# A change to a kernel

A Trainium2 kernel in raw Bass. Each change is traced through the code before it is run; then its result is given, and at the end why.

## The kernel

This version passes the check below. Parts that the changes do not touch are left out, as marked.

~~~python
from contextlib import ExitStack
import numpy as np
import concourse.bass as bass
from concourse import mybir
F32 = mybir.dt.float32
BF16 = mybir.dt.bfloat16
U32 = mybir.dt.uint32
ALU = mybir.AluOpType
ACT = mybir.ActivationFunctionType
AX_X = mybir.AxisListType.X
ds = bass.ds
B, IMG, TXT, D = 128, 224, 32, 64
GRID = 8
NTOK = GRID * GRID + TXT
P = 128
G = 4
NG = B // G
GC = G * D
FC = (G // 2) * NTOK
# ... lines 20 to 22 left out
NX = 64
SLOT = 128
NBLK = 2 * B * NTOK // SLOT + NX
# ... lines 26 to 35 stand in the diff
    eng.wait_ge(sem, value)
def grouped(eng, n, *stages, unroll=2):
    lmax = max(lag for lag, _ in stages)
    lo = -(-(lmax + 2) // unroll) * unroll
    def step(t, first, last):
        for lag, stage in stages:
            if isinstance(t, int) and not first <= t - lag < last:
                continue
            stage(t - lag, (t - lag) % unroll)
    for t in range(lo):
        step(t, 0, n)
    with eng.Fori(lo // unroll, n // unroll) as turn:
        for u in range(unroll):
            for lag, stage in stages:
                stage(turn * unroll + (u - lag), (u - lag) % unroll)
    for t in range(n, n + lmax):
        step(t, 0, n)
class Link:
    def __init__(self, eng, sem, g, per, at=0):
        self.eng, self.sem, self.base, self.per, self.n = eng, sem, g * per + at, per - at, 0
    def __call__(self, ins):
        self.n += 1
        assert self.n <= self.per
        ins.then_inc(self.sem, 1)
        self.eng.wait_ge(self.sem, self.base + self.n)
def build(nc, t_in, out):
    ctx = ExitStack()
    with ctx:
        def sb(name, shape, dt=F32):
            return ctx.enter_context(nc.sbuf_tensor(name, shape, dt))
        def sem(name):
            return ctx.enter_context(nc.semaphore(name))
        class Arena:
            def __init__(self, tile):
                self.tile, self.at = tile, 0
            def __call__(self, name, shape):
                n = int(np.prod(shape[1:]))
                t = self.tile[0:shape[0], self.at:self.at + n]
                self.at += n
                assert self.at <= self.tile.shape[1], name
                dims = " ".join(f"d{i}" for i in range(len(shape) - 1))
                sizes = {f"d{i}": v for i, v in enumerate(shape[1:])}
                return t if len(shape) == 2 else t.rearrange(f"p ({dims}) -> p {dims}", **sizes)
        PS = ctx.enter_context(nc.psum_tensor("PS", [P, 8, 512], F32))
# ... lines 80 to 82 left out
        H = sb("H", [NTOK, B * D])
        XR = sb("XR", [P, B * D])
        ident = sb("ident", [P, P])
        loads, late_loads, zeroed = [], [], []
        def weight(name, shape, *parts):
            w = sb(name, shape)
            for where, src in parts:
                loads.append((w[where], src))
            return w
# ... lines 92 to 94 left out
        every = slice(None)
# ... lines 96 to 162 left out
        def spread(v, reps, n):
            return bass.AP(v.tensor, v.offset, [[0, reps], [1, n]])
# ... lines 165 to 177 left out
        c_g1, c_b1, c_g2, c_b2, c_w, c_u = (both("c_" + n, t_in["L1_attn_" + n]) for n in
                                            ("g1", "b1", "g2", "b2", "spatial_decay", "spatial_first"))
        c_start = tabs("c_start", [P, FC])
        c_decay = tabs("c_decay", [P, FC])
        d_wr = diagonal("d_wr", t_in["L1_ffn_Wr"])
# ... lines 183 to 192 stand in the diff
        t0, ta, tb, tc, td = (Arena(arena) for _ in range(5))
        ximg = t0("ximg", [RB, 2, G, 2, IMG])
        Y1 = XR[0:RB, :].rearrange("p (c r n) -> p c r n", c=2, r=4)
# ... lines 196 to 199 left out
        ones = sb("ones", [1, P])
        mhalf = sb("mhalf", [P, 16])
        stat = sb("stat", [P, 2, 3, 8])
        rstd = sb("rstd", [P, 2, 8])
        xc = sb("xc", [P, 2, GC])
        sq = sb("sq", [P, 2, GC])
        xn = sb("xn", [P, 2, GC])
        xF = sb("xF", [P, 2, FC])
# ... lines 208 to 272 left out
        w1 = tc("w1", [P, FC])
        w2 = tc("w2", [P, FC])
        w3 = tc("w3", [P, FC])
        w4 = tc("w4", [P, FC])
        sy = tc("sy", [P, FC])
# ... lines 278 to 308 stand in the diff
        img_in = [sem("img_in0"), sem("img_in1")]
        const_set, mask_set = sem("const_set"), sem("mask_set")
        rows_done, rows_kept = sem("rows_done"), sem("rows_kept")
        cols_done, cols_kept = sem("cols_done"), sem("cols_kept")
        wrep_done, gsel_done = sem("wrep_done"), sem("gsel_done")
        tok_done, tok_kept = sem("tok_done"), sem("tok_kept")
        tokT_done, tokT_kept = sem("tokT_done"), sem("tokT_kept")
        hank_done, rope_chain, rope_set = sem("hank_done"), sem("rope_chain"), sem("rope_set")
        ln_chain = sem("ln_chain")
        ln_var, ln_rstd, ln_xn = sem("ln_var"), sem("ln_rstd"), sem("ln_xn")
        ln_xT, ln_xF = sem("ln_xT"), sem("ln_xF")
        a_proj, a_silu = sem("a_proj"), sem("a_silu")
        a_rope, a_kpart, a_ropec = sem("a_rope"), sem("a_kpart"), sem("a_ropec")
        a_qk_done, a_kern, a_kernc = sem("a_qk_done"), sem("a_kern"), sem("a_kernc")
        a_av, a_uo, a_wo_done, a_h = sem("a_av"), sem("a_uo"), sem("a_wo_done"), sem("a_h")
        (b_sx, b_sxF, b_vs, b_vx, b_pad, b_k, b_kk, b_q, b_qk, b_s, b_max, b_sub, b_exp, b_pt, b_ptk, b_av, b_avk, b_bt, b_den, b_o, b_om, b_oT, b_oF, b_gate, b_gd, b_ge, b_gs, b_m1, b_pw1, b_r1, b_hn, b_fxT, b_fxF, b_fc1, b_h1, b_fc2, b_y, b_yT, b_pw2, b_r2, b_fo, b_foT, b_foF, b_fg, b_wd, b_we, b_h, b_chain4, b_chain5) = map(sem, (
            "b_sx b_sxF b_vs b_vx b_pad b_k b_kk b_q b_qk b_s b_max b_sub b_exp b_pt b_ptk b_av b_avk b_bt b_den b_o b_om b_oT b_oF b_gate b_gd b_ge b_gs b_m1 b_pw1 b_r1 b_hn b_fxT b_fxF b_fc1 b_h1 b_fc2 b_y b_yT b_pw2 b_r2 b_fo b_foT b_foF b_fg b_wd b_we b_h b_chain4 b_chain5").split())
        (c_kv, c_kvS, c_chain, c_arg, c_exp, c_sy, c_wod, c_x1, c_x2, c_var2, c_rstd2, c_xn2, c_xT2, c_h2F, c_ff, c_krS, c_kkS, c_r2S, c_vfd, c_fc, c_h, tab_set) = map(sem, (
# ... lines 327 to 334 stand in the diff
        block = ctx.enter_context(nc.Block())
        x_img = t_in["x"].rearrange("(g i) o (c p) w -> g p (i o c) w", i=G, c=2)
        def bank(i, parts, cols):
            return PS[0:parts, i, 0:cols]
        def hgroup(g):
            return H[:, ds(g * GC, GC)]
        def ln_sums(eng, g, u, k):
            c = ln_chain
            c0 = k * NG * 5 + g * 5
            v = hgroup(g).rearrange("p (b d) -> p b d", d=D)
            s = stat[0:NTOK, u, 0, 0:G]
            m = stat[0:NTOK, u, 1, 0:G]
            xcg, sqg = xc[0:NTOK, u, :], sq[0:NTOK, u, :]
            eng.tensor_reduce(s, v, AX_X, ALU.add).then_inc(c, 1)
            eng.wait_ge(c, c0 + 1)
            eng.tensor_scalar(m, s, -1.0 / D, None, ALU.mult).then_inc(c, 1)
            eng.wait_ge(c, c0 + 2)
            eng.tensor_tensor(xcg.rearrange("p (b d) -> p b d", d=D), v,
                              m.unsqueeze(2).broadcast_to([NTOK, G, D]), ALU.add).then_inc(c, 1)
            eng.wait_ge(c, c0 + 3)
            eng.tensor_tensor(sqg, xcg, xcg, ALU.mult).then_inc(c, 1)
            eng.wait_ge(c, c0 + 4)
            eng.tensor_reduce(s, sqg.rearrange("p (b d) -> p b d", d=D), AX_X, ALU.add).then_inc(c, 1)
            eng.wait_ge(c, c0 + 5)
        @block.sync
# ... lines 360 to 366 stand in the diff
                         t_in["txt"].rearrange("b t d -> t b d")).then_inc(txt_in, 16)
            def load_images(g, u):
                wait(sp, rows_done, g - 1)
# ... lines 370 to 393 stand in the diff
                             H[:, c * CH * D:(c + 1) * CH * D].rearrange("p (b d) -> p b d", d=D)).then_inc(out_sem, 16)
            sp.wait_ge(out_sem, 16 * (B // CH))
        @block.tensor
        def _(pe):
# ... lines 398 to 448 left out
            def a_project(g, u):
# ... lines 450 to 459 left out
                for q in range(2):
                    mm = pe.matmul(PS[0:NTOK, V_, q * 256:(q + 1) * 256], xF[:, u, q * NTOK:(q + 1) * NTOK],
                                   a_wv[:, :, :].rearrange("p k e -> p (k e)"), start=False, stop=True,
                                   skip_group_check=True)
# ... lines 464 to 494 left out
            def to_features(src, dst_bank, rows=NTOK):
                for q in range(2):
                    mm = pe.transpose(PS[:, dst_bank, q * NTOK:(q + 1) * NTOK], src[:, q * P:(q + 1) * P],
                                      ident[0:NTOK, 0:NTOK])
                return mm
# ... lines 500 to 655 left out
            def c_transpose2(g, u):
                pe.wait_ge(c_xn2, g + 1)
                wait(pe, c_h2F, g)
                to_features(xn2[:, u, :], T2).then_inc(c_xT2, 1)
# ... lines 660 to 680 left out
            grouped(pe, NG, (1, c_transpose), (3, c_transpose2), (1, c_kvr), (3, c_mix), (2, c_out), (3, c_values))
            pe.wait_ge(c_h, NG)
# ... lines 683 to 721 stand in the diff
                wait(pe, e_h, g - 1)
                for k in range(EB):
                    mm = pe.matmul(PS[:, 2 + u % 2, k * SLOT:(k + 1) * SLOT], wx[0:D + 1, u, k, 0:NHX],
                                   xT[:, u % 2, k * SLOT:(k + 1) * SLOT], start=True, stop=True)
                mm.then_inc(e_up, 1)
            def e_output(g, u):
# ... lines 728 to 736 stand in the diff
        def _(act):
            act.wait_ge(weights_in, 16 * len(loads))
# ... lines 739 to 754 left out
            for k in range(B // 8):
                act.wait_ge(tokT_done, k + 1)
                act.activation(H[0:64, k * 512:(k + 1) * 512], bank(k % 2, 64, 512), ACT.Identity).then_inc(tokT_kept, 1)
            T_, B_, S_, U_, V_ = range(5)
            def a_features(g, u):
                act.wait_ge(ln_xT, g + 1)
                wait(act, a_proj, (g - 1) * 4)
                act.activation(xF[:, u, :], bank(T_, P, FC), ACT.Identity, bias=a_lnb[:, :],
                               scale=a_lnw[:, :]).then_inc(ln_xF, 1)
            def a_silus(g, u):
                wait(act, a_rope, g - 1)
                wait(act, a_uo, g - 1)
                for k, (bk, dst, bias) in enumerate(((B_, Bs, a_bb), (S_, Bw, a_bs), (U_, U, a_bu))):
                    act.wait_ge(a_proj, g * 4 + k + 1)
                    act.activation(dst[:, u, :], bank(bk, P, G * NTOK), ACT.Silu, bias=bias[:, :]).then_inc(a_silu, 1)
# ... lines 770 to 774 left out
            def copy_out(dst, src, **kw):
                return act.activation(dst, src, ACT.Identity, **kw)
# ... lines 777 to 849 left out
            act.wait_ge(tab_set, 3)
            T_, A_, R_, OO, T2, K0, K1, ZZ = range(8)
            def c_features(g, u):
                act.wait_ge(ln_xT, 2 * NG + g + 1)
                wait(act, c_kv, g - 1)
                act.activation(xF[:, u, :], bank(T_, P, FC), ACT.Identity, bias=c_b1[:, :], scale=c_g1[:, :]).then_inc(ln_xF, 1)
# ... lines 856 to 870 left out
            def c_relu2(g, u):
# ... lines 872 to 875 left out
                act.activation(r2S[:, :], PS[0:NTOK, ZZ, 0:GC], ACT.Tanh, scale=0.5).then_inc(c_r2S, 1)
                act.wait_ge(c_krS, g + 1)
                act.activation(kk2[:, :, :], kr[:, :, :], ACT.Square).then_inc(c_kkS, 1)
            grouped(act, NG, (1, c_features), (3, c_features2), (1, c_kvs), (3, c_relu2), (2, c_exps))
            act.wait_ge(c_h, NG)
# ... lines 881 to 908 stand in the diff
            pool.memset(mhalf[:, :], -0.5).then_inc(const_set, 1)
            pool.memset(Vx[:, :, :, :].rearrange("p a b c -> p (a b c)"), 0.0).then_inc(const_set, 1)
# ... lines 911 to 919 left out
            def a_power(g, u):
                pool.wait_ge(ln_var, g + 1)
                wait(pool, ln_xn, g - 1)
                pool.tensor_tensor(rstd[0:NTOK, u, 0:G], stat[0:NTOK, u, 2, 0:G], mhalf[0:NTOK, 0:G],
                                   ALU.pow).then_inc(ln_rstd, 1)
            def a_kparts(g, u):
                pool.wait_ge(a_silu, g * 4 + 2)
                wait(pool, a_rope, g - 1)
                for dst, src, tab in ((ka, Bs, rk[0]), (kb, Bw, rk[1])):
                    pool.tensor_tensor(dst[:, u, :].rearrange("p (b t) -> p b t", b=G),
                                       src[:, u, :].rearrange("p (b t) -> p b t", b=G),
                                       tab[:, :].unsqueeze(1).broadcast_to([P, G, NTOK]), ALU.mult).then_inc(a_kpart, 1)
            grouped(pool, NG, (0, a_power), (1, a_kparts))
            pool.wait_ge(a_h, NG)
            def b_power(g, u):
                pool.wait_ge(ln_var, NG + g + 1)
                wait(pool, ln_xn, NG + g - 1)
                pool.tensor_tensor(rstd[0:NTOK, u, 0:G], stat[0:NTOK, u, 2, 0:G], mhalf[0:NTOK, 0:G],
                                   ALU.pow).then_inc(ln_rstd, 1)
# ... lines 939 to 947 left out
            def b_weigh(g, u):
                pool.wait_ge(b_gs, g + 1)
                wait(pool, b_pw1, g)
                pool.tensor_tensor(M1[:, :].rearrange("p (m d) -> p m d", d=DH),
                                   OT[:, u, :, :].rearrange("p b (m d) -> p (b m) d", d=DH),
                                   gs[:, :].unsqueeze(2).broadcast_to([NTOK, G * NM, DH]), ALU.mult).then_inc(b_m1, 1)
            def b_pow1(g, u):
                pool.wait_ge(b_pw1, g + 1)
                pool.tensor_tensor(hst[:, 3, :], hst[:, 2, :], mhalf[0:NTOK, :], ALU.pow).then_inc(b_r1, 1)
            def b_pow2(g, u):
                pool.wait_ge(b_pw2, g + 1)
                pool.tensor_tensor(hst[:, 3, :], hst[:, 2, :], mhalf[0:NTOK, :], ALU.pow).then_inc(b_r2, 1)
# ... lines 960 to 962 left out
            def c_power(g, u):
                pool.wait_ge(ln_var, 2 * NG + g + 1)
                wait(pool, ln_xn, 2 * NG + g - 1)
                pool.tensor_tensor(rstd[0:NTOK, u, :], stat[0:NTOK, u, 2, :], mhalf[0:NTOK, 0:2 * G],
                                   ALU.pow).then_inc(ln_rstd, 1)
            def c_power2(g, u):
                pool.wait_ge(c_var2, g + 1)
                wait(pool, c_xn2, g - 1)
                pool.tensor_tensor(hst2[:, u, G:2 * G], hst2[:, u, 0:G], mhalf[0:NTOK, 0:G], ALU.pow).then_inc(c_rstd2, 1)
            grouped(pool, NG, (0, c_power), (2, c_power2))
            pool.wait_ge(c_h, NG)
# ... lines 974 to 999 stand in the diff
            n = 0
            for (w, b_), (ws, bs_), (t0, t1, t2) in (((a_qk[0], a_qk[1]), (a_qks[0], a_qks[1]), rq),
# ... lines 1002 to 1019 left out
            dve.wait_ge(tokT_kept, B // 8)
            dve.wait_ge(txt_in, 16)
            K_, O_, W_ = 5, 6, 7
            def a_ln(g, u):
                wait(dve, ln_rstd, g - 1)
                ln_sums(dve, g, u, 0)
                dve.tensor_scalar(stat[0:NTOK, u, 2, 0:G], stat[0:NTOK, u, 0, 0:G], (1 + EPS5) / D,
                                  EPS5 * EPS5, ALU.mult, ALU.add).then_inc(ln_var, 1)
            def a_norm(g, u):
                dve.wait_ge(ln_rstd, g + 1)
                wait(dve, ln_xT, g - 1)
# ... lines 1031 to 1221 left out
            def rows_of(t):
                return t.rearrange("p (b d) -> p b d", d=D)
            def c_ln(g, u):
                wait(dve, ln_rstd, 2 * NG + g - 1)
                ln_sums(dve, g, u, 2)
                s_ = stat[0:NTOK, u, 0, 0:G]
# ... lines 1228 to 1249 left out
            def c_wkv2(g, u):
# ... lines 1251 to 1264 left out
                dve.tensor_tensor(sy[:, :], w3[:, :], w2[:, :], ALU.mult).then_inc(c_sy, 1)
            def c_resid(g, u):
# ... lines 1267 to 1272 left out
                s_, m_ = hst2[:, u, 0:G], hst2[:, u, G:2 * G]
# ... lines 1274 to 1280 left out
                dve.tensor_scalar(s_, s_, 1.0 / D, EPS5, ALU.mult, ALU.add).then_inc(c_var2, 1)
            def c_norm2(g, u):
                dve.wait_ge(c_rstd2, g + 1)
                wait(dve, c_xT2, g - 1)
                dve.tensor_tensor(rows_of(xn2[:, u, :]), rows_of(hc2[:, u, :]),
                                  hst2[:, u, G:2 * G].unsqueeze(2).broadcast_to([NTOK, G, D]), ALU.mult).then_inc(c_xn2, 1)
            def c_end(g, u):
                dve.wait_ge(c_vfd, g + 1)
                link = Link(dve, c_fc, g, 3)
                link(dve.scalar_tensor_tensor(fT2[:, :], r2S[:, :], 1.0, PS[0:NTOK, ZZ, GC:2 * GC], ALU.add, ALU.mult))
                link(dve.scalar_tensor_tensor(fT2[:, :], fT2[:, :], 0.5, X2[:, u, :], ALU.mult, ALU.add))
                link(dve.tensor_tensor(hgroup(g), hgroup(g), fT2[:, :], ALU.add))
# ... lines 1293 to 1374 stand in the diff
                link(dve.tensor_tensor(rows_of(Y2g[:, t]), rows_of(Y2g[:, t]), gate[1], ALU.mult))
                link(dve.tensor_tensor(XR[0:NTOK, t], XR[0:NTOK, t], Y2g[:, t], ALU.add))
                dve.tensor_tensor(H[:, t], H[:, t], XR[0:NTOK, t], ALU.add).then_inc(d_comb, 1)
# ... lines 1378 to 1382 left out
def _constants():
# ... lines 1384 to 1396 left out
        sel[m, r, c] = 1
    half = E_ATT // 2
    inv = (10000.0 ** (-np.arange(half, dtype=np.float32) / np.float32(half))).astype(np.float32)
# ... lines 1400 to 1405 stand in the diff
    }
def kernel(**inputs):
# ... lines 1408 to 1410 left out
    arrays, t_in = {}, {}
# ... lines 1412 to 1414 left out
              "t_fc2_w": ("L0_ffn_fc2_w", (1, 0), (DH, DH)), "t_gate_w": ("L0_ffn_gate_w", (0, 2, 1), (NH, NE * DH, NE))}
    for name, (source, axes, shape) in turned.items():
        inputs[name] = np.ascontiguousarray(np.transpose(inputs[source], axes)).reshape(shape)
# ... lines 1418 to 1425 stand in the diff
        arrays[f"in_{name}_dram"] = a
        t_in[name] = nc.dram_tensor(f"in_{name}_dram", a.shape, mybir.dt.from_np(a.dtype), kind="ExternalInput").ap()
    out = nc.dram_tensor("out_0_dram", (B, NTOK, D), F32, kind="ExternalOutput").ap()
# ... lines 1429 to 1431 left out
~~~

## The check

Each version is built for the chip and then run in the instruction-level simulator with its race detector on. The run must end, and the outputs must be finite and agree with the reference within bounds. A version can fail by a data race, a semaphore race, a deadlock, NaN or inf, wrong values, a read of memory that it has not written, or a refusal by the build. The simulator fills memory that was never written with NaN and refuses most reads of bytes that still belong to an earlier tile. The race detector takes semaphore waits and drains, with what follows from them, as order. Queue order serves between TensorE's matmuls and transposes, except in the row-tile case below; on another engine it does not order a compute instruction's write after an earlier compute instruction's read, whatever the distance. It also counts as data races, when nothing orders them, two engines on one PSUM bank and 32-partition quadrant, reads included; two matmuls from different row tiles of one tiling mode into one bank and quadrant; and two Pool instructions in which different Q7 cores both read or both write the same 16 partitions, the cores being counted from each operand's start partition. A wait on an engine's compute instruction covers its earlier compute instructions. Most reads of SBUF or PSUM bytes last written under another tensor's name are refused, padding included.

## Change 1, to the kernel above

~~~diff
--- before.py
+++ after.py
@@ -26,10 +26,15 @@
 NHX = 128
 EB = 4
 CH = B // 4
+GD = 8
+NR = B // GD
+GDC = GD * D
+ROW = D + 1
+TRASH = 2 * B * NTOK
 NU = G * NH
 E_ATT = 128
 EPS5, EPS8 = 1e-5, 1e-8
-C_LINKS, D_LINKS = 14, 12
+C_LINKS = 14
 def wait(eng, sem, value):
     if isinstance(value, int) and value <= 0:
         return
@@ -183,10 +188,12 @@
         d_br = weight("d_br", [1, G, NX],
                       *[((every, b, every), t_in["L1_ffn_br"].rearrange("(o e) -> o e", o=1)) for b in range(G)])
         d_tri = weight("d_tri", [NTOK, NTOK], ((every, every), t_in["c_tri"][0:NTOK, 0:NTOK]))
-        d_trix = weight("d_trix", [NX, NX], ((every, every), t_in["c_tri"][0:NX, 0:NX]))
-        d_iota = weight("d_iota", [NTOK, NBLK], ((every, every), spread(t_in["c_iota"], NTOK, NBLK)))
+        d_iota = weight("d_iota", [P, NX], ((every, every), spread(t_in["c_iota"], P, NX)))
+        d_step = weight("d_step", [P, 9], ((every, every), t_in["c_step"]))
+        d_tokf = weight("d_tokf", [NTOK, B * 2], ((every, every), t_in["c_tok"]))
+        d_tok = sb("d_tok", [NTOK, NR, GD, 2], U32)
         d_trib = sb("d_trib", [NTOK, NTOK], BF16)
-        d_oneb = sb("d_oneb", [NTOK, 1], BF16)
+        d_oneb = sb("d_oneb", [NTOK, P], BF16)
         onesq = sb("onesq", [P, P])
         cmask = tabs("cmask", [NTOK, NE, NTOK // 2]).bitcast(BF16)
         identb = tabs("identb", [NTOK, NTOK // 2]).bitcast(BF16)
@@ -278,31 +285,43 @@
         fT = tc("fT", [NTOK, GC])
         def bf(name, n):
             return td(name, [NTOK, n // 2]).bitcast(BF16)
-        OH1, OH2, OHs = (bf(n, B * NX) for n in ("OH1", "OH2", "OHs"))
-        OD = td("OD", [NTOK, B * NX])
-        Lg = sb("Lg", [NTOK, 2, G, NX])
-        m8 = sb("m8", [NTOK, 2, G, 8])
-        i8 = sb("i8", [NTOK, 2, G, 8], U32)
+        OH = [bf(f"OH{u}", 2 * GD * NX) for u in range(2)]
+        OHs = [bf(f"OHs{u}", GD * NX) for u in range(2)]
+        dxc = td("dxc", [NTOK, 2, GDC])
+        dsq = td("dsq", [NTOK, GDC])
+        dxn = td("dxn", [NTOK, 2, GDC])
+        dxF = td("dxF", [P, 2, 2 * FC])
+        dst = td("dst", [NTOK, 2, 4, GD])
+        Lg = td("Lg", [NTOK, 2, GD, NX])
+        m8 = td("m8", [NTOK, 2, GD, 8])
+        i8 = td("i8", [NTOK, 2, GD, 8]).bitcast(U32)
+        TI = td("TI", [NTOK, 2, 2, GD])
+        slx = td("slx", [NTOK, GDC])
+        slg = td("slg", [NTOK, GDC])
+        slp = td("slp", [NTOK, 2, GDC])
+        TS_ = td("TS_", [NTOK, 2 * GD])
+        cc, cap, off = (td(n, [P, 2, NX]) for n in ("cc", "cap", "off"))
+        fill, offn, dif, capx, ccx = (td(n, [P, NX]) for n in ("fill", "offn", "dif", "capx", "ccx"))
+        over = td("over", [P, NX, 7])
+        nb = td("nb", [P, 2, NX + 1])
+        tab1, tab2, tabx = (td(n, [P, 2, NX]) for n in ("tab1", "tab2", "tabx"))
+        bex = td("bex", [P, 2])
+        SLu = sb("SLu", [NTOK, 2, 2, GD], U32)
         TV = sb("TV", [NTOK, 2, B])
-        TI = sb("TI", [NTOK, 2, B])
-        TS_ = sb("TS_", [NTOK, 2, B])
-        SLu = sb("SLu", [NTOK, 2, B], U32)
-        cnt = sb("cnt", [NX, 3, B])
-        cs = sb("cs", [NX, 8])
-        cmp = sb("cmp", [NX, NBLK])
-        blk = sb("blk", [1, NBLK])
         blku = sb("blku", [1, NBLK], U32)
+        XG = Arena(XR)("XG", [NTOK, 2, GD, 2, ROW])
         te = Arena(arena)
-        xb = te("xb", [P, 4, EB, D])
-        wx = te("wx", [P, 4, EB, NHX + D])
+        xb = te("xb", [P, 4, EB, ROW])
+        wx = te("wx", [P, 4, EB, NHX + 2 * D])
         xT = te("xT", [D + 1, 2, EB * SLOT])
         hT = te("hT", [P, 2, EB * SLOT])
         yb = te("yb", [P, 2, EB, D])
         Y2g = te("Y2g", [NTOK, B * D])
-        zt = sb("zt", [P, 1024])
+        zt = sb("zt", [P, 16, ROW])
+        ztf = sb("ztf", [P, 16])
         wpack = t_in["t_experts"]
-        XD = nc.dram_tensor("routed_rows", (NBLK * SLOT, D), F32, kind="Internal").ap()
-        YD = nc.dram_tensor("expert_rows", (NBLK * SLOT, D), F32, kind="Internal").ap()
+        XD = nc.dram_tensor("routed_rows", (NBLK * SLOT, ROW), F32, kind="Internal").ap()
+        YD = nc.dram_tensor("expert_rows", (TRASH + P, D), F32, kind="Internal").ap()
         weights_in = sem("weights_in")
         late_in, zeros_set = sem("late_in"), sem("zeros_set")
         txt_in = sem("txt_in")
@@ -327,8 +346,9 @@
             "c_kv c_kvS c_chain c_arg c_exp c_sy c_wod c_x1 c_x2 c_var2 c_rstd2 c_xn2 c_xT2 c_h2F c_ff c_krS c_kkS c_r2S c_vfd c_fc c_h tab_set").split())
         c_tab = sem("c_tab")
         out_sem = sem("out_sem")
-        (d_xr, d_lg, d_lgS, d_m8, d_i8, d_top, d_chain, d_diff, d_exp, d_oh, d_cnt, d_nblk, d_base, d_off, d_rank, d_rankS, d_slots, d_cmp, d_blkp, d_blk, zeros_out, scat, e_ones, e_xT, e_xTs, e_up, e_h, e_down, e_y, e_go, d_go, d_sum, d_comb) = map(sem, (
-            "d_xr d_lg d_lgS d_m8 d_i8 d_top d_chain d_diff d_exp d_oh d_cnt d_nblk d_base d_off d_rank d_rankS d_slots d_cmp d_blkp d_blk zeros_out scat e_ones e_xT e_xTs e_up e_h e_down e_y e_go d_go d_sum d_comb").split())
+        (d_lg, d_lgS, d_m8, d_i8, d_top, d_ohs, d_rank, d_book, d_cell, d_slots, d_rows, d_tokc, d_exp, d_diff, d_fin, d_blkp, d_blk, zt_set, zeros_out, e_ones, e_xT, e_xTs, e_up, e_h, e_down, e_y, go, d_comb) = map(sem, (
+            "d_lg d_lgS d_m8 d_i8 d_top d_ohs d_rank d_book d_cell d_slots d_rows d_tokc d_exp d_diff d_fin d_blkp d_blk zt_set zeros_out e_ones e_xT e_xTs e_up e_h e_down e_y go d_comb").split())
+        scat = [sem(f"scat{u}") for u in range(2)]
         e_in = [sem(f"e_in{u}") for u in range(4)]
         e_st = [sem(f"e_st{u}") for u in range(2)]
         gath = [sem(f"gath{c}") for c in range(4)]
@@ -360,7 +380,7 @@
         def _(sp):
             for dst, src in loads:
                 sp.dma_start(dst, src).then_inc(weights_in, 16)
-            sp.wait_ge(zeros_set, len(zeroed) + 1)
+            sp.wait_ge(zeros_set, len(zeroed))
             for dst, src in late_loads:
                 sp.dma_start(dst, src).then_inc(late_in, 16)
             sp.dma_start(H[GRID * GRID:NTOK, :].rearrange("p (b d) -> p b d", d=D),
@@ -370,24 +390,28 @@
                 sp.dma_start(ximg[:, u, :, :, :].rearrange("p i c w -> p (i c) w"),
                              x_img[ds(g, 1)].rearrange("o p n w -> p (o n) w")).then_inc(img_in[u], 16)
             grouped(sp, NG, (0, load_images))
-            sp.wait_ge(zeros_set, len(zeroed) + 1)
-            xd = XD.rearrange("(n p r) d -> n p (r d)", p=P, r=1024 // D)
+            sp.wait_ge(zt_set, 3)
+            xd = XD.rearrange("(n p r) d -> n p (r d)", p=P, r=16)
             for n in range(xd.shape[0]):
-                sp.dma_start(xd[n], zt[:, :]).then_inc(zeros_out, 16)
+                sp.dma_start(xd[n], zt[:, :, :].rearrange("p r d -> p (r d)")).then_inc(zeros_out, 16)
             def load_blocks(g, u):
-                wait(sp, e_down, g - 3)
+                wait(sp, e_st[u % 2], (g - 2 - u % 2) * 32)
                 sp.dma_start(xb[:, u, :, :], XD[ds(g * (EB * SLOT), EB * SLOT)].rearrange("(k p) d -> p k d", p=P)
                              ).then_inc(e_in[u], 16)
                 for k in range(EB):
                     e = sp.value_load(blku[0:1, ds(g * EB + k, 1)], min_val=0, max_val=NX - 1)
                     sp.dma_start(wx[:, u, k, :], wpack[ds(e, 1)].rearrange("o p w -> p (o w)")).then_inc(e_in[u], 16)
-            def store_blocks(g, u):
-                sp.wait_ge(e_y, g + 1)
-                sp.dma_start(YD[ds(g * (EB * SLOT), EB * SLOT)].rearrange("(k p) d -> p k d", p=P),
-                             yb[:, u % 2, :, :]).then_inc(e_st[u % 2], 16)
-            sp.wait_ge(scat, 16 * 2 * B)
+            for u in range(2):
+                sp.wait_ge(scat[u], 16 * B)
             sp.wait_ge(d_blk, 1)
-            grouped(sp, NBLK // EB, (0, load_blocks), (3, store_blocks), unroll=4)
+            grouped(sp, NBLK // EB, (0, load_blocks), unroll=4)
+            for st in e_st:
+                sp.wait_ge(st, 16 * NBLK // 2)
+            yd = YD[0:TRASH, :].rearrange("(k t b) d -> k t (b d)", k=2, t=NTOK)
+            for c in range(B // CH):
+                for k, dst in enumerate((XR, Y2g)):
+                    sp.dma_start(dst[0:NTOK, c * CH * D:(c + 1) * CH * D],
+                                 yd[k, :, c * CH * D:(c + 1) * CH * D]).then_inc(gath[c], 16)
             for c in range(B // CH):
                 sp.wait_ge(d_comb, c + 1)
                 sp.dma_start(out[c * CH:(c + 1) * CH].rearrange("b t d -> t b d"),
@@ -683,39 +707,43 @@
             def d_transpose(g, u):
                 pe.wait_ge(ln_xn, 3 * NG + g + 1)
                 wait(pe, ln_xF, 3 * NG + g)
-                to_features(xn[0:NTOK, u, :], 0).then_inc(ln_xT, 1)
+                for q in range(4):
+                    mm = pe.transpose(PS[:, 0, q * NTOK:(q + 1) * NTOK], dxn[:, u, q * P:(q + 1) * P], ident[0:NTOK, 0:NTOK])
+                mm.then_inc(ln_xT, 1)
             def d_logits(g, u):
                 pe.wait_ge(ln_xF, 3 * NG + g + 1)
                 wait(pe, d_lgS, g)
-                pe.matmul(bank(1, NTOK, G * NX), ones[:, 0:NTOK], d_br[:, :, :].rearrange("p b e -> p (b e)"),
+                pe.matmul(bank(1, NTOK, GD * NX), ones[:, 0:NTOK],
+                          d_br[:, :, :].rearrange("p b e -> p (b e)").unsqueeze(1).broadcast_to([1, GD // G, G * NX]),
                           start=True, stop=True)
-                for q in range(2):
-                    mm = pe.matmul(PS[0:NTOK, 1, q * 2 * NX:(q + 1) * 2 * NX], xF[:, u, q * NTOK:(q + 1) * NTOK],
+                for q in range(4):
+                    mm = pe.matmul(PS[0:NTOK, 1, q * 2 * NX:(q + 1) * 2 * NX], dxF[:, u, q * NTOK:(q + 1) * NTOK],
                                    flat(d_wr), start=False, stop=True, skip_group_check=True)
                 mm.then_inc(d_lg, 1)
-            grouped(pe, NG, (1, d_transpose), (1, d_logits))
-            pe.wait_ge(d_oh, 3)
-            for b in range(B):
-                mm = pe.matmul(PS[0:NX, 2, b:b + 1], OHs[:, b * NX:(b + 1) * NX], d_oneb[:, :], start=True, stop=True)
-            mm.then_inc(d_cnt, 1)
-            pe.wait_ge(d_nblk, 1)
-            pe.matmul(PS[0:NX, 3, 0:1], d_trix[:, :], cs[:, 0:1], start=True, stop=True).then_inc(d_base, 1)
-            pe.wait_ge(d_cmp, 1)
-            pe.matmul(PS[0:1, 3, 0:NBLK], onesq[0:NX, 0:1], cmp[:, :], start=True, stop=True).then_inc(d_blkp, 1)
-            pe.wait_ge(d_off, 1)
             def d_ranks(g, u):
-                wait(pe, d_rankS, g - 1)
-                pe.matmul(bank(4 + u, NTOK, 512), onesq[0:NX, 0:NTOK], OD[0:NX, ds(g * 512, 512)], start=True, stop=False)
-                pe.matmul(bank(4 + u, NTOK, 512), d_trib[:, :], OHs[:, ds(g * 512, 512)], start=False,
-                          stop=True).then_inc(d_rank, 1)
-            grouped(pe, B // 8, (0, d_ranks))
+                pe.wait_ge(d_ohs, g + 1)
+                wait(pe, d_slots, g - 1)
+                pe.matmul(bank(2 + u, NTOK, GD * NX), d_trib[:, :], OHs[u][:, :], start=True, stop=True)
+                for b in range(1, GD):
+                    pe.matmul(PS[0:NTOK, 2 + u, b * NX:GD * NX], d_oneb[:, 0:NTOK], OHs[u][:, 0:(GD - b) * NX],
+                              start=False, stop=True, skip_group_check=True)
+                for b in range(GD):
+                    mm = pe.matmul(bank(4 + u, P, NX), d_oneb[:, :], OHs[u][:, b * NX:(b + 1) * NX],
+                                   start=(b == 0), stop=(b == GD - 1))
+                mm.then_inc(d_rank, 1)
+            pe.wait_ge(tab_set, 5)
+            grouped(pe, NR, (1, d_transpose), (1, d_logits), (1, d_ranks))
+            pe.wait_ge(d_fin, 1)
+            for h in range(2):
+                mm = pe.matmul(PS[0:1, 6, h * P:(h + 1) * P], bex[:, h:h + 1], ident[:, :], start=True, stop=True)
+            mm.then_inc(d_blkp, 1)
             pe.wait_ge(e_ones, 2)
             def e_transpose(g, u):
                 pe.wait_ge(e_in[u], (g - u) * (4 * (1 + EB)) + 16 * (1 + EB))
                 wait(pe, e_xTs, g - 1)
-                pe.sem_inc(e_go, 1)
+                pe.sem_inc(go, 1)
                 for k in range(EB):
-                    mm = pe.transpose(PS[0:D, u % 2, k * SLOT:(k + 1) * SLOT], xb[:, u, k, :], ident[:, :])
+                    mm = pe.transpose(PS[0:D, u % 2, k * SLOT:(k + 1) * SLOT], xb[:, u, k, 0:D], ident[:, :])
                 mm.then_inc(e_xT, 1)
             def e_hidden(g, u):
                 pe.wait_ge(e_xTs, g + 1)
@@ -728,9 +756,8 @@
                 pe.wait_ge(e_h, g + 1)
                 wait(pe, e_y, g - 1)
                 for k in range(EB):
-                    o = PS[:, 4 + u % 2, k * D:(k + 1) * D]
-                    pe.matmul(o, hT[:, u % 2, k * SLOT:(k + 1) * SLOT], wx[:, u, k, NHX:NHX + D], start=True, stop=False)
-                    mm = pe.matmul(o, onesq[96:97, :], wx[96:97, u, k, 0:D], start=False, stop=True)
+                    mm = pe.matmul(PS[:, 4 + u % 2, k * D:(k + 1) * D], hT[:, u % 2, k * SLOT:(k + 1) * SLOT],
+                                   wx[:, u, k, NHX:NHX + D], start=True, stop=True)
                 mm.then_inc(e_down, 1)
             grouped(pe, NBLK // EB, (0, e_transpose), (2, e_output), (1, e_hidden), unroll=4)
         @block.scalar
@@ -881,28 +908,32 @@
             def d_features(g, u):
                 act.wait_ge(ln_xT, 3 * NG + g + 1)
                 wait(act, d_lg, g - 1)
-                copy_out(xF[:, u, :], bank(0, P, FC)).then_inc(ln_xF, 1)
+                copy_out(dxF[:, u, :], bank(0, P, 2 * FC)).then_inc(ln_xF, 1)
+            def d_keep(g, u):
+                act.wait_ge(ln_xn, 3 * NG + g + 1)
+                wait(act, scat[u], (g - u) * (8 * 2 * GD))
+                copy_out(XG[:, u, :, :, 0:D], dxn[:, u, :].rearrange("p (b d) -> p b d", d=D).unsqueeze(2)
+                         .broadcast_to([NTOK, GD, 2, D])).then_inc(d_rows, 1)
             def d_logitsS(g, u):
                 act.wait_ge(d_lg, g + 1)
-                wait(act, d_i8, (g - 1) * G)
-                copy_out(Lg[:, u, :, :], bank(1, NTOK, G * NX).rearrange("p (b e) -> p b e", b=G)).then_inc(d_lgS, 1)
-            grouped(act, NG, (1, d_features), (1, d_logitsS))
+                wait(act, d_i8, (g - 1) * GD)
+                copy_out(Lg[:, u, :, :], bank(1, NTOK, GD * NX).rearrange("p (b e) -> p b e", b=GD)).then_inc(d_lgS, 1)
+            grouped(act, NR, (1, d_features), (1, d_logitsS), (1, d_keep))
             act.wait_ge(d_diff, 1)
             act.activation(TV[:, 1, :], TV[:, 1, :], ACT.Exp).then_inc(d_exp, 1)
             def e_rows(g, u):
                 act.wait_ge(e_xT, g + 1)
                 wait(act, e_up, g - 1)
                 copy_out(xT[0:D, u % 2, :], bank(u % 2, D, EB * SLOT)).then_inc(e_xTs, 1)
-            def e_out(g, u):
-                act.wait_ge(e_down, g + 1)
-                wait(act, e_st[u % 2], (g - u % 2) * 8)
-                copy_out(yb[:, u % 2, :, :], bank(4 + u % 2, P, EB * D).rearrange("p (k d) -> p k d", k=EB)).then_inc(e_y, 1)
-            grouped(act, NBLK // EB, (0, e_rows), (2, e_out), unroll=4)
+            grouped(act, NBLK // EB, (0, e_rows), unroll=4)
         @block.gpsimd
         def _(pool):
             for tile in zeroed:
                 pool.memset(tile[:], 0.0).then_inc(zeros_set, 1)
-            pool.memset(zt[:, :], 0.0).then_inc(zeros_set, 1)
+            pool.memset(zt[:, :, :].rearrange("p r d -> p (r d)"), 0.0).then_inc(zt_set, 1)
+            pool.memset(ztf[:, :], float(TRASH)).then_inc(zt_set, 1)
+            pool.wait_ge(zt_set, 2)
+            pool.tensor_copy(zt.bitcast(U32)[:, :, D], ztf[:, :]).then_inc(zt_set, 1)
             pool.memset(onesq[:, :], 1.0).then_inc(const_set, 1)
             pool.memset(d_oneb[:, :], 1.0).then_inc(const_set, 1)
             pool.memset(ones[:, :], 1.0).then_inc(const_set, 1)
@@ -974,26 +1005,29 @@
             def d_power(g, u):
                 pool.wait_ge(ln_var, 3 * NG + g + 1)
                 wait(pool, ln_xn, 3 * NG + g - 1)
-                pool.tensor_tensor(rstd[0:NTOK, u, 0:G], stat[0:NTOK, u, 2, 0:G], mhalf[0:NTOK, 0:G],
-                                   ALU.pow).then_inc(ln_rstd, 1)
-            def d_keep(g, u):
-                pool.wait_ge(ln_xn, 3 * NG + g + 1)
-                pool.tensor_copy(XR[0:NTOK, ds(g * GC, GC)], xn[0:NTOK, u, :]).then_inc(d_xr, 1)
-            grouped(pool, NG, (0, d_power), (1, d_keep))
-            pool.wait_ge(zeros_out, 16 * (NBLK * SLOT * D // (P * 1024)))
-            pool.wait_ge(d_slots, 1)
-            pool.wait_ge(d_xr, NG)
-            for b in range(B):
-                for k in range(2):
-                    pool.indirect_dma_start(XD, bass.IndirectOffsetOnAxis(SLu[:, k, b:b + 1], 0),
-                                            XR[0:NTOK, b * D:(b + 1) * D], None).then_inc(scat, 16)
-            pool.wait_ge(scat, 16 * 2 * B)
-            for st in e_st:
-                pool.wait_ge(st, 16 * (NBLK // EB // 2))
-            for b in range(B):
-                for k, dst in enumerate((XR, Y2g)):
-                    pool.indirect_dma_start(dst[0:NTOK, b * D:(b + 1) * D], None, YD,
-                                            bass.IndirectOffsetOnAxis(SLu[:, k, b:b + 1], 0)).then_inc(gath[b // CH], 16)
+                pool.tensor_tensor(dst[:, u, 3, :], dst[:, u, 2, :], mhalf[0:NTOK, 0:GD], ALU.pow).then_inc(ln_rstd, 1)
+            def d_label(g, u):
+                wait(pool, scat[u], (g - u) * (8 * 2 * GD))
+                pool.tensor_copy(XG.bitcast(U32)[:, u, :, :, D], d_tok[:, ds(g, 1), :, :].rearrange("p o b k -> p (o b) k")).then_inc(d_tokc, 1)
+            def d_scatter(g, u):
+                pool.wait_ge(d_slots, g + 1)
+                pool.wait_ge(d_rows, g + 1)
+                pool.wait_ge(d_tokc, g + 1)
+                pool.sem_inc(go, 1)
+                for b in range(GD):
+                    for k in range(2):
+                        pool.indirect_dma_start(XD, bass.IndirectOffsetOnAxis(SLu[:, u, k, b:b + 1], 0),
+                                                XG[:, u, b, k, :], None).then_inc(scat[u], 16)
+            pool.wait_ge(zeros_out, 16 * (NBLK // 16))
+            pool.wait_ge(tab_set, 4)
+            grouped(pool, NR, (0, d_power), (1, d_label), (2, d_scatter))
+            def e_back(g, u):
+                pool.wait_ge(e_y, g + 1)
+                pool.sem_inc(go, 1)
+                for k in range(EB):
+                    pool.indirect_dma_start(YD, bass.IndirectOffsetOnAxis(xb.bitcast(U32)[:, u, k, D:D + 1], 0),
+                                            yb[:, u % 2, k, :], None).then_inc(e_st[u % 2], 16)
+            grouped(pool, NBLK // EB, (2, e_back), unroll=4)
         @block.vector
         def _(dve):
             dve.wait_ge(weights_in, 16 * len(loads))
@@ -1293,82 +1327,116 @@
                 dve.sem_inc(c_h, 1)
             grouped(dve, NG, (2, c_wkv1), (0, c_ln), (2, c_wkv2), (3, c_end), (2, c_resid), (0, c_norm), (2, c_norm2))
             dve.wait_ge(c_h, NG)
-            def d_ln(g, u):
+            link = Link(dve, tab_set, 0, 5, 3)
+            link(dve.tensor_copy(d_tok[:, :, :, :].rearrange("p r b k -> p (r b k)"), d_tokf[:, :]))
+            link(dve.tensor_copy(d_trib[:, :], d_tri[:, :]))
+            link = Link(dve, c_tab, 0, 10, 5)
+            for t in (cc, cap, off, tabx):
+                link(dve.memset(t[:, :, :].rearrange("p a e -> p (a e)"), 0.0))
+            link(dve.memset(nb[:, :, :].rearrange("p a e -> p (a e)"), 0.0))
+            def sums_of(t):
+                return t.rearrange("p (b d) -> p b d", d=D)
+            def d_sums(g, u):
                 wait(dve, ln_rstd, 3 * NG + g - 1)
-                ln_sums(dve, g, u, 3)
-                dve.tensor_scalar(stat[0:NTOK, u, 2, 0:G], stat[0:NTOK, u, 0, 0:G], 1.0 / D, EPS5,
-                                  ALU.mult, ALU.add).then_inc(ln_var, 1)
+                link = Link(dve, ln_chain, g, 5)
+                link.base += 3 * NG * 5
+                v, s_, m_ = sums_of(H[:, ds(g * GDC, GDC)]), dst[:, u, 0, :], dst[:, u, 1, :]
+                link(dve.tensor_reduce(s_, v, AX_X, ALU.add))
+                link(dve.tensor_scalar(m_, s_, -1.0 / D, None, ALU.mult))
+                link(dve.tensor_tensor(sums_of(dxc[:, u, :]), v, m_.unsqueeze(2).broadcast_to([NTOK, GD, D]), ALU.add))
+                link(dve.tensor_tensor(dsq[:, :], dxc[:, u, :], dxc[:, u, :], ALU.mult))
+                link(dve.tensor_reduce(s_, sums_of(dsq[:, :]), AX_X, ALU.add))
+                dve.tensor_scalar(dst[:, u, 2, :], s_, 1.0 / D, EPS5, ALU.mult, ALU.add).then_inc(ln_var, 1)
             def d_norm(g, u):
                 dve.wait_ge(ln_rstd, 3 * NG + g + 1)
                 wait(dve, ln_xT, 3 * NG + g - 1)
-                wait(dve, d_xr, g - 1)
-                dve.tensor_tensor(rows_of(xn[0:NTOK, u, :]), rows_of(xc[0:NTOK, u, :]),
-                                  rstd[0:NTOK, u, 0:G].unsqueeze(2).broadcast_to([NTOK, G, D]), ALU.mult).then_inc(ln_xn, 1)
+                wait(dve, d_rows, g - 1)
+                dve.tensor_tensor(sums_of(dxn[:, u, :]), sums_of(dxc[:, u, :]),
+                                  dst[:, u, 3, :].unsqueeze(2).broadcast_to([NTOK, GD, D]), ALU.mult).then_inc(ln_xn, 1)
             def d_best(g, u):
                 dve.wait_ge(d_lgS, g + 1)
-                dve.sem_inc(d_go, 1)
-                for b in range(G):
+                dve.sem_inc(go, 1)
+                for b in range(GD):
                     dve.max(out=m8[:, u, b, :], in_=Lg[:, u, b, :]).then_inc(d_m8, 1)
-                dve.wait_ge(d_m8, g * G + G)
-                dve.sem_inc(d_go, 1)
-                for b in range(G):
+                dve.wait_ge(d_m8, g * GD + GD)
+                dve.sem_inc(go, 1)
+                for b in range(GD):
                     dve.max_index(out=i8[:, u, b, :], in_max=m8[:, u, b, :], in_values=Lg[:, u, b, :]).then_inc(d_i8, 1)
-                dve.tensor_copy(TV[:, :, ds(g * G, G)], m8[:, u, :, 0:2].rearrange("p b k -> p k b")).then_inc(d_top, 1)
-                dve.wait_ge(d_i8, g * G + G)
-                dve.tensor_copy(TI[:, :, ds(g * G, G)], i8[:, u, :, 0:2].rearrange("p b k -> p k b")).then_inc(d_top, 1)
-            grouped(dve, NG, (2, d_best), (0, d_ln), (0, d_norm))
-            dve.wait_ge(d_top, 2 * NG)
-            dve.tensor_copy(d_trib[:, :], d_tri[:, :]).then_inc(d_oh, 1)
+                dve.tensor_copy(TV[:, :, ds(g * GD, GD)], m8[:, u, :, 0:2].rearrange("p b k -> p k b"))
+                dve.wait_ge(d_i8, g * GD + GD)
+                dve.tensor_copy(TI[:, u, :, :], i8[:, u, :, 0:2].rearrange("p b k -> p k b")).then_inc(d_top, 1)
+                dve.wait_ge(d_top, g * 2 + 1)
+                wait(dve, d_rank, g - 1)
+                dve.tensor_tensor(OH[u][:, :].rearrange("p (m e) -> p m e", e=NX),
+                                  TI[:, u, :, :].rearrange("p k b -> p (k b)").unsqueeze(2).broadcast_to([NTOK, 2 * GD, NX]),
+                                  d_iota[0:NTOK, :].unsqueeze(1).broadcast_to([NTOK, 2 * GD, NX]), ALU.is_equal).then_inc(d_top, 1)
+                dve.wait_ge(d_top, g * 2 + 2)
+                dve.tensor_tensor(OHs[u][:, :], OH[u][:, 0:GD * NX], OH[u][:, GD * NX:2 * GD * NX], ALU.add).then_inc(d_ohs, 1)
+            def d_places(g, u):
+                n = 1 - u
+                dve.wait_ge(d_rank, g + 1)
+                dve.tensor_tensor(capx[:, :], cap[:, u, :], off[:, u, :], ALU.add)
+                dve.tensor_tensor(ccx[:, :], cc[:, u, :], off[:, u, :], ALU.add)
+                link = Link(dve, d_book, g, 12)
+                link(dve.tensor_tensor(cc[:, n, :], cc[:, u, :], bank(4 + u, P, NX), ALU.add))
+                link(dve.tensor_tensor(fill[:, :], cc[:, n, :], cap[:, u, :], ALU.subtract))
+                link(dve.tensor_tensor(over[:, :, :], fill[:, :].unsqueeze(2).broadcast_to([P, NX, 7]),
+                                       d_step[:, 2:9].unsqueeze(1).broadcast_to([P, NX, 7]), ALU.is_gt))
+                link(dve.tensor_copy(nb[:, 0, 0:1], nb[:, 1, NX:NX + 1]))
+                link(dve.tensor_reduce(nb[:, 0, 1:NX + 1], over[:, :, :], AX_X, ALU.add))
+                link(dve.tensor_tensor_scan(nb[:, 1, :], onesq[:, 0:NX + 1], nb[:, 0, :], 0.0, ALU.mult, ALU.add))
+                dve.scalar_tensor_tensor(cap[:, n, :], nb[:, 0, 1:NX + 1], float(SLOT), cap[:, u, :], ALU.mult, ALU.add)
+                link(dve.scalar_tensor_tensor(offn[:, :], nb[:, 1, 0:NX], float(SLOT), cap[:, u, :], ALU.mult, ALU.subtract))
+                link(dve.tensor_tensor(dif[:, :], offn[:, :], off[:, u, :], ALU.subtract))
+                x, y = slx[:, :].rearrange("p (b e) -> p b e", e=NX), slg[:, :].rearrange("p (b e) -> p b e", e=NX)
+                def each(t):
+                    return t[0:NTOK, :].unsqueeze(1).broadcast_to([NTOK, GD, NX])
+                link(dve.tensor_tensor(x, bank(2 + u, NTOK, GD * NX).rearrange("p (b e) -> p b e", e=NX), each(ccx), ALU.add))
+                link(dve.tensor_tensor(y, x, each(capx), ALU.is_ge))
+                link(dve.tensor_tensor(y, y, each(dif), ALU.mult))
+                link(dve.tensor_tensor(x, x, y, ALU.add))
+                dve.tensor_tensor(slp[:, :, :], slx[:, :].unsqueeze(1).broadcast_to([NTOK, 2, GDC]),
+                                  OH[u][:, :].rearrange("p (k m) -> p k m", k=2), ALU.mult).then_inc(d_cell, 1)
+                dve.scalar_tensor_tensor(fill[:, :], nb[:, 0, 1:NX + 1], 0.0, dif[:, :], ALU.is_gt, ALU.mult)
+                j = d_step[:, 0:2].unsqueeze(2).broadcast_to([P, 2, NX])
+                dve.tensor_tensor(tab1[:, :, :], nb[:, 1, 0:NX].unsqueeze(1).broadcast_to([P, 2, NX]), j, ALU.is_le)
+                dve.tensor_tensor(tab2[:, :, :], nb[:, 1, 1:NX + 1].unsqueeze(1).broadcast_to([P, 2, NX]), j, ALU.is_le).then_inc(d_cell, 1)
+                dve.wait_ge(d_cell, g * 4 + 2)
+                dve.tensor_reduce(TS_[:, :], slp[:, :, :].rearrange("p k (b e) -> p (k b) e", e=NX), AX_X, ALU.add)
+                dve.tensor_tensor(off[:, n, :], off[:, u, :], fill[:, :], ALU.add)
+                dve.tensor_tensor(tab1[:, :, :], tab1[:, :, :], tab2[:, :, :], ALU.subtract).then_inc(d_cell, 1)
+                dve.wait_ge(d_cell, g * 4 + 3)
+                wait(dve, scat[u], (g - u) * (8 * 2 * GD))
+                dve.tensor_copy(SLu[:, u, :, :].rearrange("p k b -> p (k b)"), TS_[:, :]).then_inc(d_slots, 1)
+                dve.tensor_tensor(tabx[:, :, :], tabx[:, :, :], tab1[:, :, :], ALU.add).then_inc(d_cell, 1)
+                dve.wait_ge(d_cell, g * 4 + 4)
+            grouped(dve, NR, (1, d_norm), (2, d_places), (0, d_sums), (1, d_best))
             dve.tensor_tensor(TV[:, 1, :], TV[:, 1, :], TV[:, 0, :], ALU.subtract).then_inc(d_diff, 1)
-            def seq(t):
-                return t.rearrange("p (b e) -> p b e", e=NX)
-            iota = d_iota[:, 0:NX].unsqueeze(1).broadcast_to([NTOK, B, NX])
-            link = Link(dve, d_chain, 0, D_LINKS)
-            for k, oh in enumerate((OH1, OH2)):
-                link(dve.tensor_tensor(seq(oh[:, :]), TI[:, k, :].unsqueeze(2).broadcast_to([NTOK, B, NX]), iota, ALU.is_equal))
-            dve.tensor_tensor(OHs[:, :], OH1[:, :], OH2[:, :], ALU.add).then_inc(d_oh, 2)
+            link = Link(dve, d_top, 0, 2 * NR + 4, 2 * NR)
+            link(dve.tensor_tensor(tab1[:, :, :], tabx[:, :, :], d_iota[:, :].unsqueeze(1).broadcast_to([P, 2, NX]), ALU.mult))
+            dve.tensor_reduce(bex[:, :], tab1[:, :, :], AX_X, ALU.add).then_inc(d_fin, 1)
             dve.wait_ge(d_exp, 1)
             link(dve.tensor_scalar(TV[:, 0, :], TV[:, 1, :], 1.0, None, ALU.add))
             link(dve.reciprocal(TV[:, 0, :], TV[:, 0, :]))
             link(dve.tensor_tensor(TV[:, 1, :], TV[:, 1, :], TV[:, 0, :], ALU.mult))
-            dve.wait_ge(d_cnt, 1)
-            link(dve.tensor_tensor_scan(cnt[:, 0, :], onesq[0:NX, 0:B], PS[0:NX, 2, 0:B], 0.0, ALU.mult, ALU.add))
-            link(dve.tensor_tensor(cnt[:, 1, :], cnt[:, 0, :], PS[0:NX, 2, 0:B], ALU.subtract))
-            link(dve.tensor_scalar(cmp[:, :], d_iota[0:NX, :], float(SLOT), cnt[:, 0, B - 1:B], ALU.mult, ALU.is_lt))
-            dve.tensor_reduce(cs[:, 0:1], cmp[:, :], AX_X, ALU.add).then_inc(d_nblk, 1)
-            dve.wait_ge(d_base, 1)
-            link(dve.tensor_scalar(cs[:, 2:3], PS[0:NX, 3, 0:1], float(SLOT), None, ALU.mult))
-            link(dve.tensor_tensor(cs[:, 3:4], PS[0:NX, 3, 0:1], cs[:, 0:1], ALU.add))
-            dve.tensor_scalar(cmp[:, :], d_iota[0:NX, :], cs[:, 3:4], None, ALU.is_ge).then_inc(d_cmp, 1)
-            link(dve.tensor_scalar(cnt[:, 2, :], cnt[:, 1, :], cs[:, 2:3], None, ALU.add))
-            dve.tensor_tensor(seq(OD[0:NX, :]), cnt[:, 2, :].unsqueeze(2).broadcast_to([NX, B, NX]),
-                              ident[0:NX, 0:NX].unsqueeze(1).broadcast_to([NX, B, NX]), ALU.mult).then_inc(d_off, 1)
             dve.wait_ge(d_blkp, 1)
-            link(dve.tensor_scalar(blk[:, :], PS[0:1, 3, 0:NBLK], float(NX - 1), None, ALU.min))
-            dve.tensor_copy(blku[:, :], blk[:, :]).then_inc(d_blk, 1)
-            def d_slot(g, u):
-                dve.wait_ge(d_rank, g + 1)
-                link = Link(dve, d_chain, g, 4)
-                link.base = D_LINKS + g * 4
-                for k, oh in enumerate((OH1, OH2)):
-                    pr = (xc, sq)[k][0:NTOK, :, :].rearrange("p a b -> p (a b)")
-                    ins = dve.tensor_tensor(pr, bank(4 + u, NTOK, 512), oh[:, ds(g * 512, 512)], ALU.mult)
-                    link(ins)
-                    ins = dve.tensor_reduce(TS_[:, k, ds(g * 8, 8)], seq(pr), AX_X, ALU.add)
-                    link(ins)
-                dve.sem_inc(d_rankS, 1)
-            grouped(dve, B // 8, (0, d_slot))
-            dve.tensor_copy(SLu[:, :, :], TS_[:, :, :]).then_inc(d_slots, 1)
+            dve.tensor_copy(blku[:, :], PS[0:1, 6, 0:NBLK]).then_inc(d_blk, 1)
+            dve.wait_ge(d_rows, NR)
             dve.memset(xT[D:D + 1, 0, :], 1.0).then_inc(e_ones, 1)
             dve.memset(xT[D:D + 1, 1, :], 1.0).then_inc(e_ones, 1)
             def e_relu(g, u):
                 dve.wait_ge(e_up, g + 1)
                 wait(dve, e_down, g - 1)
                 dve.tensor_scalar(hT[:, u % 2, :], bank(2 + u % 2, P, EB * SLOT), 0.0, None, ALU.max).then_inc(e_h, 1)
-            grouped(dve, NBLK // EB, (1, e_relu), unroll=4)
-            link = Link(dve, d_sum, 0, 2 * (B // CH))
+            def e_out(g, u):
+                dve.wait_ge(e_down, g + 1)
+                wait(dve, e_st[u % 2], (g - u % 2) * 32)
+                dve.tensor_tensor(yb[:, u % 2, :, :], PS[:, 4 + u % 2, 0:EB * D].rearrange("p (k d) -> p k d", k=EB),
+                                  wx[:, u, :, NHX + D:NHX + 2 * D], ALU.add).then_inc(e_y, 1)
+            grouped(dve, NBLK // EB, (1, e_relu), (2, e_out), unroll=4)
+            link = Link(dve, c_tab, 0, 10 + 2 * (B // CH), 10)
             for c in range(B // CH):
-                dve.wait_ge(gath[c], 16 * 2 * CH)
+                dve.wait_ge(gath[c], 16 * 2)
                 t = slice(c * CH * D, (c + 1) * CH * D)
                 gate = [TV[:, k, c * CH:(c + 1) * CH].unsqueeze(2).broadcast_to([NTOK, CH, D]) for k in range(2)]
                 dve.tensor_tensor(rows_of(XR[0:NTOK, t]), rows_of(XR[0:NTOK, t]), gate[0], ALU.mult)
@@ -1400,6 +1468,8 @@
     ang = np.arange(NTOK, dtype=np.float32)[None, :] * inv[:, None]
     return {
         "c_tri": np.triu(np.ones((P, P)), 1), "c_iota": np.arange(NBLK),
+        "c_step": np.concatenate([np.arange(NBLK).reshape(2, P).T, np.tile(SLOT * np.arange(7), (P, 1))], axis=1),
+        "c_tok": (np.arange(NTOK)[:, None, None] * B + np.arange(B)[None, :, None] + B * NTOK * np.arange(2)).reshape(NTOK, 2 * B),
         "c_ident": np.eye(P), "c_antid": np.eye(NTOK)[::-1], "c_filt": filt.T, "c_sel": sel.reshape(7, P),
         "c_jmask": (np.arange(P)[:, None] % GRID == np.arange(GRID)[None, :]),
         "c_cos": np.concatenate([np.cos(ang)] * 2), "c_sin": np.concatenate([-np.sin(ang), np.sin(ang)]),
@@ -1418,8 +1488,8 @@
     for source in {v[0] for v in turned.values()}:
         del inputs[source]
     w1, b1, w2, b2 = (inputs.pop("L1_ffn_" + n) for n in ("W1", "b1", "W2", "b2"))
-    pack = np.zeros((NX, P, NHX + D), np.float32)
-    pack[:, 0:D, 0:NHX], pack[:, D, 0:NHX], pack[:, 96, 0:D], pack[:, :, NHX:] = w1, b1, b2, w2
+    pack = np.zeros((NX, P, NHX + 2 * D), np.float32)
+    pack[:, 0:D, 0:NHX], pack[:, D, 0:NHX], pack[:, :, NHX:NHX + D], pack[:, :, NHX + D:] = w1, b1, w2, b2[:, None, :]
     inputs["t_experts"] = pack
     for name, a in list(inputs.items()) + [(k, np.ascontiguousarray(v, dtype=np.float32)) for k, v in _constants().items()]:
         a = np.ascontiguousarray(a)
~~~

### Trace

1. Hunks in order.
   - Constants: GD=8, NR=16, GDC=512, ROW=65, TRASH=24576. NBLK stays 256.
   - Weights: `d_iota` [128,64], `d_step` [128,9], `d_tokf`/`d_tok` (token row numbers), and `d_oneb` widened to 128 columns.
   - Buffers: most router tiles move into `td`. `XG` lies over XR. `xb` and XD rows hold 65 words. `wx` gains a replicated b2. YD is indexed by token.
   - Semaphores: `scat[2]`, a shared `go`, `d_book`, `d_cell`, `zt_set`; `tab_set` and `c_tab` are reused.
   - SP: zero fill, block loads, two plain gathers per chunk.
   - PE: ranks per group in banks 2+u and 4+u; block experts in bank 6.
   - ACT: `d_keep` writes XG. `e_out` moves to DVE.
   - Pool: labels, streamed scatters, `e_back`.
   - DVE: incremental slot book. Host: constants and pack.

2. Zero fill. XD has 32768 rows, and "(n p r)" with 128×16 gives n=16, so `zeros_out` reaches 256 = 16*(NBLK//16). Pool sets `zt_set` to 2 by memsets, waits 2, then writes U32 24576 into column D. SP waits 3. `zeros_set` now counts only `zeroed`, and SP's wait drops the +1 to match. Padding rows are thus written before any block load.

3. Slot arithmetic, first group: cc=cap=off=0. For expert e with count 130, `fill`=130 and steps 0,128,...,768 give 2 blocks. The scan starts from `nb[:,0,0]`, the former total, so `nb[1,e]` is the exclusive start s. offn=128s-0. A rank r≥cap gets r+dif+off = 128s+r. Next group: cap=256, off=128s; rank 130 gives 128s+130, and rank 256 opens a new block at 128s'. One group holds at most 768 rows of an expert, so six blocks; seven steps suffice. The total is at most 192+64=256 blocks. Slots are unique.

4. Ranks on PE: `d_trib` gives the strict prefix inside a batch with start=True over the whole bank. Shifted all-ones matmuls then add batches 0..d-1 with start=False on columns whose bits the first set. Counts go to bank 4+u, 128 partitions. Reuse: `wait(pe, d_slots, g - 1)` means group g-2 has been read from both banks. That holds.

5. DVE links in `d_places`: cc, fill, over, copy, reduce, scan, offn, dif, x, y, y, x make 12, equal to `Link(dve, d_book, g, 12)`. Does the unlinked `cap[:, n, :]` write race with the next group's reads? The following link is a later DVE increment and is waited, so it covers cap. `off[n]` precedes the third `d_cell` increment, which is waited. `TS_` is read by the SLu copy ahead of the fourth, also waited. Four `d_cell` increments per group match g*4.

6. `d_best`: d_m8 and d_i8 rise by 8 per group, d_top by 2. `OH[u]` is rewritten at tick g+1, after `d_places(g-2)` at tick g. `OHs[u]` is guarded by `wait(dve, d_rank, g - 1)`. `Link(dve, d_top, 0, 2 * NR + 4, 2 * NR)` has exactly four later links: tab1, add, reciprocal, mult.

7. XG and scat. Each group issues 16 DMAs, 256 counts, on `scat[u]`; (g-u)*128 at g=2 is 256, at g=14 is 1792, and the end is 2048=16*B. Can group g's increments fill an earlier wait? `SLu[u]` and XG[u] are rewritten only after g-2's full count, so one group per semaphore is in flight. ACT writes columns 0:64 and Pool column 64, disjoint bytes; d_scatter waits for d_slots, d_rows and d_tokc.

8. Deadlock in the router. At tick t Pool does power(t), label(t-1), scatter(t-2). Scatter(t-2) needs DVE places(t-2) at tick t, which needs scatter(t-4). DVE norm(t-1) needs keep(t-3), which needs scatter(t-5). PE ranks(g) needs best(g) at DVE tick g+1, and places(g) comes at g+2. No cycle.

9. Arena overlap. `xb` and `wx` cover words 0..5135 and `td` starts with OH, OHs, dxc, dsq, dxn, dxF. SP starts loading after all scat and `d_blk`. scat implies d_rows (ACT's reads of dxn); `d_blk` implies the PE reads through d_blkp and the DVE work before it. DVE's xT memset waits `d_rows` too. The arena's declared size is among left-out lines; te grows by 1040 words to 15888.

10. Expert loop. Loads for g=4 wait e_st[0]≥(4-2)*32=64, group 0's four DMAs; g=5 waits e_st[1]≥64; g=63 waits 1920=30 groups, the last being 59. Could group 2's increments supply the 64? `e_out(2)` itself waits e_st[0]≥64 before e_y, so no. PE's e_in wait at g=4 is 4*20+80=160, two loads of 80. xT, hT, yb and the banks keep waits through e_up, e_down, e_y and e_st. e_out reads one PSUM input and b2 from wx, whose slot is freed only by e_st. `go` is never waited on.

11. Return path. `c_tok` is t*128+b+12288k, and `yd` splits (k t b) the same way, so every row 0..24575 is written once. U32 labels pass DMA as raw words, and PE reads only 0:D. Gathers wait for 2048 on each e_st; XR is free by then. DVE waits 32 on `gath[c]`, two DMAs.

12. Padding slots all carry row 24576. Are the unordered `e_back` DMAs a race there? The Trainium skill warns that repeated indices in one scatter keep one writer's data and that nothing orders DMAs across the engines. Row 24576 is excluded by `YD[0:TRASH, :]`, so the values cannot matter. Whether the detector flags data-dependent rows cannot be settled from the code; an address-exact one would see four DMAs meet there. The passing kernel's many unordered scatters to XD show only that the whole tensor is not charged, since those slots were disjoint. This stays open.

13. Legality. The bias matmul's rhs is [1,2,256] against a 512-column output: equal counts, one bank. The name `dst` is now a tile; printed loops that rebind it are inside sp or inner functions, and Pool's old loop is gone. `c_tab` base 5 and `tab_set` base 3 rest partly on left-out lines; ACT's wait for 3 agrees with the latter. `tab_set` 4 releases d_tok, 5 releases d_trib. bex holds experts ≤63, exact through the identity matmul.

14. Weighing: counts, slots, waits and lifetimes close. The riskiest new access is the shared trash row of `e_back`, harmless in value by `YD[0:TRASH, :]` yet a possible reported write-write race. The forecast is a pass, with a data race as the alternative.

Verdict before the run: it passes the check (chance of passing: 60 in 100).

### Result

The version failed with a data race.

~~~text
RaceCondition: Single-core race (core 0)
WRITE(expert_rows) without proper synchronization with prior op WRITE(expert_rows) that updates e_st0 to 16, but this WRITE only waited on e_st0 >= 0. Both are SDMA packets (numbered per (queue, engine) ring, over the whole run, in the order their producers registered them): prior is packets on SWDGE queue 0 (qPoolDynamic) engines 14,15 (#256 on engine 0); current is packets on SWDGE queue 0 (qPoolDynamic) engines 1,2,3,4,5,6,7,8,9,10,11,12,13,14,15 (#260 on engine 0): the two DMAs spray these bytes over their engines differently (or the simulator does not know which engine moves which byte of [cut]
Prior Instruction I-8126 :  PL DMACopy out=[dt.float32@expert_rows_set:[[64, 24704], [1, 64]]] in=[dt.float32@arena_set+7184:[[22528, 128], [1, 64]], dt.uint32@arena_set+64:[[22528, 128], [1, 1]], R[Pool_last_index_8124]] queue=qPoolDynamic mode=Copy oob_is_err=True cce_op=AluOpType.bypass single_packet=False ant_dge_precooked=False  update:S[e_st0]+=16
Current Instruction I-8140 :  PL DMACopy out=[dt.float32@expert_rows_set:[[64, 24704], [1, 64]]] in=[dt.float32@arena_set+7440:[[22528, 128], [1, 64]], dt.uint32@arena_set+324:[[22528, 128], [1, 1]], R[Pool_last_index_8138]] queue=qPoolDynamic mode=Copy oob_is_err=True cce_op=AluOpType.bypass single_packet=False ant_dge_precooked=False  update:S[e_st1]+=16
~~~

## Trying a fix

Step 12 already found it: padding slots share row 24576. In the message group 0's `e_back` DMA (I-8126, e_st0 to 16) meets group 1's I-8140 in `expert_rows`, without a wait. Every padding slot in concurrently running blocks needs its own row past `TRASH`.

~~~diff
--- before.py
+++ after.py
@@ -319,8 +319,8 @@
         Y2g = te("Y2g", [NTOK, B * D])
         zt = sb("zt", [P, 16, ROW])
-        ztf = sb("ztf", [P, 16])
+        ztf = weight("ztf", [P, 16], ((every, every), t_in["c_pad"]))
         wpack = t_in["t_experts"]
         XD = nc.dram_tensor("routed_rows", (NBLK * SLOT, ROW), F32, kind="Internal").ap()
-        YD = nc.dram_tensor("expert_rows", (TRASH + P, D), F32, kind="Internal").ap()
+        YD = nc.dram_tensor("expert_rows", (TRASH + 16 * P, D), F32, kind="Internal").ap()
         weights_in = sem("weights_in")
         late_in, zeros_set = sem("late_in"), sem("zeros_set")
@@ -391,5 +391,5 @@
                              x_img[ds(g, 1)].rearrange("o p n w -> p (o n) w")).then_inc(img_in[u], 16)
             grouped(sp, NG, (0, load_images))
-            sp.wait_ge(zt_set, 3)
+            sp.wait_ge(zt_set, 2)
             xd = XD.rearrange("(n p r) d -> n p (r d)", p=P, r=16)
             for n in range(xd.shape[0]):
@@ -932,6 +932,6 @@
                 pool.memset(tile[:], 0.0).then_inc(zeros_set, 1)
             pool.memset(zt[:, :, :].rearrange("p r d -> p (r d)"), 0.0).then_inc(zt_set, 1)
-            pool.memset(ztf[:, :], float(TRASH)).then_inc(zt_set, 1)
-            pool.wait_ge(zt_set, 2)
+            pool.wait_ge(weights_in, 16 * len(loads))
+            pool.wait_ge(zt_set, 1)
             pool.tensor_copy(zt.bitcast(U32)[:, :, D], ztf[:, :]).then_inc(zt_set, 1)
             pool.memset(onesq[:, :], 1.0).then_inc(const_set, 1)
@@ -1469,4 +1469,5 @@
     return {
         "c_tri": np.triu(np.ones((P, P)), 1), "c_iota": np.arange(NBLK),
+        "c_pad": TRASH + np.arange(16 * P).reshape(P, 16),
         "c_step": np.concatenate([np.arange(NBLK).reshape(2, P).T, np.tile(SLOT * np.arange(7), (P, 1))], axis=1),
         "c_tok": (np.arange(NTOK)[:, None, None] * B + np.arange(B)[None, :, None] + B * NTOK * np.arange(2)).reshape(NTOK, 2 * B),
~~~

Labels become 24576 + 16p + r, so they repeat only every 2048 slots, that is every four groups. `e_out` of group g waits for all `e_st` counts through g-2 before `e_y` releases `e_back`, so a reused row is ordered. The constant needs one more load, which Pool awaits; `zt_set` now ends at 2. The remaining risk is a later fault in the expert loop or the combine that this race hid. A pass is likelier. Chance of passing: 77 in 100.

The patched version passed the check.

The pass confirms that the shared dummy row was the fault, and the patch cures it. It was not run on a chip. "needs its own row" is too strong, since ordering the DMAs would serve too. `e_out(g)` waits only on `e_st[u % 2]`; rows recur within one parity, so the argument stands. Given up: 1920 further `YD` rows, one more load, and overlap of Pool's remaining setup with the weight loads.

## Why change 1 failed

The rule comes from the check: two DMA writes of the same bytes need to be ordered, even when nobody reads them. The Trainium skill's DMA page likewise says that one queue does not order two DMAs. Before the change `store_blocks` wrote each block to its own rows of `YD`, so no two stores met.

On a chip (not run) the unordered writes of the failing version should not change the output: the gathers read `YD[0:TRASH, :]`, never that row.

The trace in hindsight. Step 12 found the place, asked the right question and left it open: "Whether the detector flags data-dependent rows cannot be settled from the code". Step 14 then called the row "harmless in value" and forecast a pass, keeping the data race only as the alternative, as though an unread value excused an unordered write. The check names any data race and makes no exception for dead bytes.

Step 12's own comparison gave no ground for a pass. The unordered scatters into `XD` in the earlier kernel passed with disjoint slots, which fits a detector that resolves the indexed rows as well as one that ignores them. The patched version still scatters into `YD` without a wait between neighbouring groups, now to distinct rows, and passes.

The count was also too small. "four DMAs meet there" takes one group, but `e_out` waits only for the group two before it on `e_st[u % 2]`, so the eight DMAs of two neighbouring groups can be in flight. The reported pair crosses groups.

The slot arithmetic of step 3, the arena words of step 9 and the wait counts of step 10 hold on recount.

To carry over. When a scatter sends its padding to one dummy row, treat that row as shared memory: DMAs in flight together that write it race under the check even if it is never read, unless those indices are dropped, made distinct or ordered by a wait or an explicit drain.
